# A change to a kernel

A Trainium2 kernel in Tile for eight cores. Each change is traced through the code before it is run; then its result is given, and at the end why.

## The inputs

From the reference program:

~~~python
kernel_name = 'mk_hybrid_d1_jaxref_r8_1b6fe1'
~~~

The reference program's inputs, by name, type and shape, before any split over the cores:

~~~text
L0_attn_a_hidden_states: bfloat16 [8, 256, 256]
L0_attn_a_q_a_w: bfloat16 [192, 256]
L0_attn_a_q_a_ln_w: bfloat16 [192]
L0_attn_a_q_a_ln_b: bfloat16 [192]
L0_attn_a_q_b_w: bfloat16 [2048, 192]
L0_attn_a_q_rope_w: bfloat16 [1024, 192]
L0_attn_a_kv_a_w: bfloat16 [128, 256]
L0_attn_a_kv_a_ln_w: bfloat16 [64]
L0_attn_a_kv_a_ln_b: bfloat16 [64]
L0_attn_a_kv_b_w: bfloat16 [4096, 64]
L0_attn_a_o_w: bfloat16 [256, 2048]
L0_attn_b_W_in: bfloat16 [1024, 256]
L0_attn_b_conv_w: bfloat16 [512, 512]
L0_attn_b_W_x: bfloat16 [160, 512]
L0_attn_b_W_dt: bfloat16 [512, 128]
L0_attn_b_b_dt: bfloat16 [512]
L0_attn_b_D: bfloat16 [512]
L0_attn_b_W_out: bfloat16 [256, 512]
L0_ffn_gate_cp: bfloat16 [2033]
L0_ffn_up_cp: bfloat16 [2033]
L0_ffn_down_cp: bfloat16 [2033]
~~~

## The kernel

This version passes the check below.

~~~python
import math
import ml_dtypes
import numpy as np
import concourse.bass as bass
from concourse import mybir
from concourse.masks import make_identity
F32 = mybir.dt.float32
BF = mybir.dt.bfloat16
AF = mybir.ActivationFunctionType
ALU = mybir.AluOpType
NCORES = 8
NT = 8
N_CP = 2033
N_SAMPLES = 262144
EPS = 1e-5
SCALE = 1.0 / math.sqrt(192.0)
ALLAX = ("core_a", "core_b", "hbm")
def input_shard_spec():
    return {
        "L0_attn_a_hidden_states": (ALLAX, None, None),
        "L0_attn_a_q_b_w": (ALLAX, None),
        "L0_attn_a_q_rope_w": (ALLAX, None),
        "L0_attn_a_kv_b_w": (ALLAX, None),
        "L0_attn_a_o_w": (None, ALLAX),
        "L0_attn_b_W_in": (None, "hbm"),
        "L0_attn_b_conv_w": (("core_a", "core_b"), None),
        "L0_attn_b_D": (("core_a", "core_b"),),
        "L0_attn_b_W_out": (ALLAX, None),
    }
def _spline_table():
    t = np.linspace(0.0, N_CP - 1.0, N_SAMPLES, dtype=np.float64)
    i = np.clip(np.floor(t).astype(np.int64), 0, N_CP - 2)
    f = (t - i).astype(np.float32).astype(np.float64)
    f2, f3 = f * f, f * f * f
    w = [0.5 * (-f + 2 * f2 - f3), 0.5 * (2 - 5 * f2 + 3 * f3), 0.5 * (f + 4 * f2 - 3 * f3), 0.5 * (-f2 + f3)]
    n = np.arange(N_SAMPLES)
    row, col = n // 256, n % 256
    core, p = row // 128, row % 128
    beta = np.zeros((NCORES, 128, NT, 256), np.float64)
    for k in range(4):
        idx = np.clip(i + k - 1, 0, N_CP - 1)
        tap = idx - (254 * core + 2 * p - 3)
        assert tap.min() >= 0 and tap.max() < NT
        np.add.at(beta, (core, p, tap, col), w[k])
    return beta.reshape(NCORES * 128, NT * 256).astype(ml_dtypes.bfloat16)
def _rope_tables():
    inv = 1.0 / 10000.0 ** (np.arange(0, 64, 2, dtype=np.float32) / 64)
    fr = np.outer(np.arange(256, dtype=np.float32), inv)
    emb = np.concatenate([fr, fr], -1)
    cos, sin = np.cos(emb), np.sin(emb)
    sgn = np.concatenate([-np.ones(32), np.ones(32)])
    ssin = sin * sgn
    cq = np.concatenate([cos.T, cos.T], 0)
    sq = np.concatenate([ssin.T, ssin.T], 0)
    ck = np.concatenate([cos[:128], cos[128:]], 1)
    sk = np.concatenate([ssin[:128], ssin[128:]], 1)
    bf = ml_dtypes.bfloat16
    return np.concatenate([cq, sq], 1).astype(bf), np.concatenate([ck, sk], 1).astype(bf)
def _run(streams):
    live = list(streams)
    while live:
        live.sort(key=lambda st: st[0])
        dt = next(live[0][1], None)
        if dt is None:
            live.pop(0)
        else:
            live[0][0] += dt
def kernel(tc, ins, outs):
    nc = tc.nc
    I = {k.replace("L0_", ""): v for k, v in ins.items()}
    out = outs[0]
    V, S, G, T = nc.vector, nc.scalar, nc.gpsimd, nc.tensor
    ENG = mybir.EngineType
    beta_d = nc.inline_tensor(_spline_table(), name="beta_tab")
    rq_np, rk_np = _rope_tables()
    ropeq_d = nc.inline_tensor(rq_np, name="ropeq_tab")
    ropek_d = nc.inline_tensor(rk_np, name="ropek_tab")
    zero_d = nc.inline_tensor(np.zeros((4, 15), ml_dtypes.bfloat16), name="zero_tab")
    cpd = nc.dram_tensor("cp_pad", [3 * 2048 + 15], BF)
    with tc.sbuf_pool(name="wp", bufs=1) as W, tc.sbuf_pool(name="wk", bufs=2) as K, \
            tc.psum_pool(name="ps", bufs=1) as PS, tc.manual_schedule():
        def st(shape, dt, name):
            return W.tile(shape, dt, name=name)
        def bank(i, dt=F32):
            return PS.tile([128, 512] if dt == F32 else [128, 1024], dt, name="b%d" % i, tag="b%d" % i, bufs=1)
        rs_ = st([96, 2, 256], BF, "rs")
        ra = st([96, 8, 512], BF, "ra")
        qs = st([96, 2, 128], BF, "qs")
        qa = st([96, 8, 256], BF, "qa")
        vs = st([128, 256], BF, "vs")
        va = st([128, 8, 256], BF, "va")
        fs = st([128, 768], BF, "fs")
        fa = st([128, 8, 768], BF, "fa")
        bs = st([128, 384], BF, "bs")
        ba = st([128, 8, 384], BF, "ba")
        os_ = st([128, 2, 256], BF, "os")
        oa = [st([128, 8, 256], BF, "oa%d" % b) for b in range(2)]
        x = st([128, 2, 256], BF, "x")
        qbw = st([128, 2, 192], BF, "qbw")
        kvbw = st([128, 4, 64], BF, "kvbw")
        qrw = st([128, 192], BF, "qrw")
        qaw = st([96, 2, 256], BF, "qaw")
        kvaw = st([128, 256], BF, "kvaw")
        ropek = st([128, 256], BF, "ropek")
        ow = st([128, 2, 256], BF, "ow")
        qlw = st([96, 2], BF, "qlw")
        qlb = st([96, 2], BF, "qlb")
        klw = st([128, 1], BF, "klw")
        klb = st([128, 1], BF, "klb")
        cw = st([128, 3, NT], BF, "cw")
        beta = st([128, NT, 256], BF, "beta")
        wix = st([128, 4, 128], BF, "wix")
        wiz = st([128, 128], BF, "wiz")
        cvw = st([128, 512], BF, "cvw")
        wo = st([32, 512], BF, "wo")
        dvec = st([128, 1], BF, "dvec")
        ropeq = st([128, 512], BF, "ropeq")
        nc.sync.dma_start(out=x[:], in_=I["attn_a_hidden_states"][0].rearrange("(b p) h -> p b h", p=128))
        nc.sync.dma_start(out=qrw[:], in_=I["attn_a_q_rope_w"][:, :])
        nc.sync.dma_start(out=qbw[:], in_=I["attn_a_q_b_w"].rearrange("(h d) l -> d h l", d=128))
        nc.sync.dma_start(out=kvbw[:], in_=I["attn_a_kv_b_w"].rearrange("(h d) l -> d h l", d=128))
        nc.sync.dma_start(out=qaw[:], in_=I["attn_a_q_a_w"].rearrange("(c p) h -> p c h", p=96))
        nc.sync.dma_start(out=kvaw[:], in_=I["attn_a_kv_a_w"][:, :])
        nc.sync.dma_start(out=ow[:], in_=I["attn_a_o_w"].rearrange("(c p) d -> p c d", p=128))
        nc.sync.dma_start(out=ropek[:], in_=ropek_d[:, :])
        pid = nc.sync.partition_id()
        with nc.allow_non_contiguous_dma(reason="per-partition norm vectors"):
            nc.sync.dma_start(out=qlw[:], in_=I["attn_a_q_a_ln_w"].rearrange("(c p) -> p c", p=96))
            nc.sync.dma_start(out=qlb[:], in_=I["attn_a_q_a_ln_b"].rearrange("(c p) -> p c", p=96))
        ident = st([128, 128], BF, "ident")
        make_identity(nc, ident[:])
        for m, nm in enumerate(("ffn_gate_cp", "ffn_up_cp", "ffn_down_cp")):
            G.dma_start(out=cpd[15 + 2048 * m:15 + 2048 * m + N_CP].rearrange("(o n) -> o n", o=1), in_=I[nm].rearrange("(o n) -> o n", o=1))
        G.dma_start(out=bass.AP(cpd, 0, [[2048, 4], [1, 15]]), in_=zero_d[:, :])
        nc.sync.dma_start(out=cw[:], in_=bass.AP(cpd, pid * 254 + 12, [[2, 128], [2048, 3], [1, NT]]))
        nc.sync.dma_start(out=ropeq[:], in_=ropeq_d[:, :])
        nc.sync.dma_start(out=beta[:], in_=beta_d[bass.ds(pid * 128, 128), :].rearrange("p (j h) -> p j h", j=NT))
        nc.sync.dma_start(out=cvw[:], in_=I["attn_b_conv_w"][:, :])
        nc.sync.dma_start(out=wiz[:], in_=I["attn_b_W_in"][bass.ds((pid // 2) * 128 + 512, 128), :])
        nc.sync.dma_start(out=wix[:], in_=I["attn_b_W_in"][0:512, :].rearrange("(c p) h -> p c h", p=128))
        mhalf = st([128, 1], F32, "mhalf")
        V.memset(mhalf[:], -0.5)
        epst = st([128, 1], F32, "epst")
        V.memset(epst[:], EPS)
        ones = st([128, 1], F32, "ones")
        V.memset(ones[:], 1.0)
        kle = st([128, 4], F32, "kle")
        V.memset(kle[:, 0:1], 1.0)
        V.memset(kle[:, 1:2], 0.0)
        V.memset(kle[:, 2:3], 1.0)
        V.memset(kle[:, 3:4], 0.0)
        qlf = st([96, 4], F32, "qlf")
        warm = st([128, 1], F32, "warm")
        S.activation(warm[:], ones[:], AF.Sqrt, bias=epst[:])
        perm = st([128, 256], BF, "perm")
        for h in range(2):
            V.tensor_copy(perm[:, h * 64:h * 64 + 64], ident[:, (1 - h) * 64:(1 - h) * 64 + 64])
            for u in range(2):
                d0, s0 = 128 + h * 64 + u * 32, (1 - h) * 64 + (1 - u) * 32
                V.tensor_copy(perm[:, d0:d0 + 32], ident[:, s0:s0 + 32])
        def rstd_pow(mv):
            ve = K.tile([128, 1], F32, name="ve")
            V.tensor_scalar(ve[:], mv[:, 1:2], EPS, None, op0=ALU.add)
            rs = K.tile([128, 1], F32, name="rs")
            G.tensor_tensor(rs[:], ve[:], mhalf[:], op=ALU.pow)
            return rs
        def rstd_sqrt(mv, n):
            sd = K.tile([128, n], F32, name="sd%d" % n)
            S.activation(sd[:], mv[:, :, 1], AF.Sqrt, bias=epst[:])
            rs = K.tile([128, n], F32, name="rq%d" % n)
            V.reciprocal(rs[:], sd[:])
            return rs
        def stats(src, dst):
            s6 = K.tile([128, 6], F32, name="s6")
            V.bn_stats(s6[:], src)
            V.bn_aggr(dst, s6[:])
        with tc.collective(replica_groups=[list(range(NCORES))],
                           shared_outs=[qa[:], va[:], fa[:], ba[:], oa[0][:], oa[1][:], ra[:]], sems=7) as cc:
            def bcast(i, dst, src):
                inc = cc.remote_dma_broadcast_einops(dst, src, remote_sem=cc.sems[i], repeat="R p f -> S p R f")
                cc.wait_inc(cc.sems[i], inc, acquire=[dst])
            def busy(n):
                pz = bank(7)
                for _ in range(n):
                    T.matmul(pz[:], lhsT=ident[:], rhs=x[:].rearrange("p b h -> p (b h)"), start=True, stop=True)
            pr = bank(4, BF)
            for c in range(2):
                for k in range(2):
                    T.transpose(pr[0:96, c * 256 + k * 128:c * 256 + k * 128 + 128], qrw[:, c * 96:c * 96 + 96], perm[:, k * 128:k * 128 + 128])
            S.activation(rs_[:].rearrange("p c f -> p (c f)"), pr[0:96, 0:512], AF.Copy)
            bcast(6, ra[:], rs_[:].rearrange("p c f -> p (c f)"))
            mvx = st([128, 2, 2], F32, "mvx")
            rx = st([128, 2], F32, "rx")
            sx = st([128, 2], F32, "sx")
            for b in range(2):
                stats(x[:, b, :], mvx[:, b, :])
                S.activation(sx[:, b:b + 1], mvx[:, b, 1:2], AF.Sqrt, bias=epst[:])
            pa = bank(3)
            for c in range(2):
                for h in range(2):
                    T.matmul(pa[0:96, c * 128 + h * 64:c * 128 + h * 64 + 64], lhsT=qbw[:, h, c * 96:c * 96 + 96],
                             rhs=kvbw[:, 2 * h, :], start=True, stop=True)
            S.activation(qs[:].rearrange("p c f -> p (c f)"), pa[0:96, 0:256], AF.Copy)
            bcast(0, qa[:], qs[:].rearrange("p c f -> p (c f)"))
            G.dma_start(out=klw[0:64, :], in_=I["attn_a_kv_a_ln_w"].rearrange("(p o) -> p o", o=1))
            G.dma_start(out=klb[0:64, :], in_=I["attn_a_kv_a_ln_b"].rearrange("(p o) -> p o", o=1))
            G.dma_start(out=dvec[:], in_=I["attn_b_D"].rearrange("(p o) -> p o", o=1))
            G.dma_start(out=wo[:], in_=I["attn_b_W_out"][:, :])
            xn = st([128, 2, 256], BF, "xn")
            for b in range(2):
                V.reciprocal(rx[:, b:b + 1], sx[:, b:b + 1])
                V.tensor_scalar(xn[:, b, :], x[:, b, :], mvx[:, b, 0:1], rx[:, b:b + 1], op0=ALU.subtract, op1=ALU.mult)
            pw = bank(0, BF)
            wat = st([128, 2, 320], BF, "wat")
            for hb in range(2):
                for c in range(2):
                    T.transpose(pw[:, hb * 320 + c * 96:hb * 320 + c * 96 + 96], qaw[:, c, hb * 128:hb * 128 + 128], ident[0:96, 0:96])
                T.transpose(pw[:, hb * 320 + 192:hb * 320 + 320], kvaw[:, hb * 128:hb * 128 + 128], ident[:])
            S.activation(wat[:].rearrange("p a b -> p (a b)"), pw[:, 0:640], AF.Copy)
            xt = st([128, 2, 256], BF, "xt")
            for b in range(2):
                px = bank(5 + b, BF)
                for hb in range(2):
                    T.transpose(px[:, hb * 128:hb * 128 + 128], xn[:, b, hb * 128:hb * 128 + 128], ident[:])
                V.tensor_copy(xt[:, :, b * 128:b * 128 + 128], px[:, 0:256].rearrange("p (a s) -> p a s", a=2))
            qn = st([128, 2, 192], BF, "qn")
            kc = st([128, 2, 193], BF, "kc")
            V.memset(kc[:, :, 192:193], 1.0)
            V.tensor_copy(qlf[:, 0:2], qlw[:])
            V.tensor_copy(qlf[:, 2:4], qlb[:])
            mvq = st([128, 2, 2], F32, "mvq")
            mvk = st([128, 2, 2], F32, "mvk")
            plk = bank(2)
            plq = bank(1)
            plq1 = bank(4)
            for b in range(2):
                for hb in range(2):
                    T.matmul((plq, plq1)[b][:, 0:192], lhsT=xt[:, hb, b * 128:b * 128 + 128], rhs=wat[:, hb, 0:192], start=(hb == 0), stop=(hb == 1))
            for b in range(2):
                for hb in range(2):
                    T.matmul(plk[:, b * 128:b * 128 + 128], lhsT=xt[:, hb, b * 128:b * 128 + 128], rhs=wat[:, hb, 192:320], start=(hb == 0), stop=(hb == 1))
            pr2 = bank(3, BF)
            for h in range(2):
                for c in range(2):
                    T.transpose(pr2[:, h * 256 + c * 128:h * 256 + c * 128 + 128], ow[:, c, h * 128:h * 128 + 128], ident[:])
            busy(5)
            for b in range(2):
                stats((plq, plq1)[b][:, 0:192], mvq[:, b, :])
            sq = K.tile([128, 2], F32, name="sdq")
            S.activation(sq[:], mvq[:, :, 1], AF.Sqrt, bias=epst[:])
            for b in range(2):
                stats(plk[:, b * 128:b * 128 + 64], mvk[:, b, :])
            sk_ = K.tile([128, 2], F32, name="sdk")
            S.activation(sk_[:], mvk[:, :, 1], AF.Sqrt, bias=epst[:])
            rq = K.tile([128, 2], F32, name="rqq")
            V.reciprocal(rq[:], sq[:])
            nmq = K.tile([128, 1], F32, name="nmq")
            V.scalar_tensor_tensor(out=nmq[:], in0=mvq[:, 1, 0:1], scalar=-1.0, in1=rq[:, 1:2], op0=ALU.mult, op1=ALU.mult)
            S.activation(qn[:, 1, :], plq1[:, 0:192], AF.Identity, scale=rq[:, 1:2], bias=nmq[:])
            V.tensor_scalar(qn[:, 0, :], plq[:, 0:192], mvq[:, 0, 0:1], rq[:, 0:1], op0=ALU.subtract, op1=ALU.mult)
            pq = [bank(6, BF), bank(0, BF)]
            for b in (1, 0):
                for c in range(2):
                    T.transpose(pq[c][0:96, b * 128:b * 128 + 128], qn[:, b, c * 96:c * 96 + 96], ident[:])
            rk = K.tile([128, 2], F32, name="rqk")
            V.reciprocal(rk[:], sk_[:])
            nmk = K.tile([128, 2], F32, name="nmk")
            V.scalar_tensor_tensor(out=nmk[:], in0=mvk[:, :, 0], scalar=-1.0, in1=rk[:], op0=ALU.mult, op1=ALU.mult)
            for b in range(2):
                S.activation(kc[:, b, 128:192], plk[:, b * 128:b * 128 + 64], AF.Identity, scale=rk[:, b:b + 1], bias=nmk[:, b:b + 1])
            owt = st([128, 2, 256], BF, "owt")
            qt = st([96, 2, 256], BF, "qt")
            V.tensor_scalar(qt[:, 0, :], pq[0][0:96, 0:256], qlf[:, 0:1], qlf[:, 2:3], op0=ALU.mult, op1=ALU.add)
            S.activation(qt[:, 1, :], pq[1][0:96, 0:256], AF.Identity, scale=qlf[:, 1:2], bias=qlf[:, 3:4])
            S.activation(kc[:, :, 0:64], kc[:, :, 128:192], AF.Copy)
            busy(2)
            ck = ropek[:, 0:128].rearrange("p (b d) -> p b d", b=2)
            sk = ropek[:, 128:256].rearrange("p (b d) -> p b d", b=2)
            pkv = plk[:, 0:256].rearrange("p (b d) -> p b d", b=2)
            k1 = K.tile([128, 2, 64], BF, name="k1")
            k2 = K.tile([128, 2, 64], BF, name="k2")
            V.tensor_tensor(k1[:], pkv[:, :, 64:128], ck, op=ALU.mult)
            V.tensor_tensor(k2[:, :, 0:32], pkv[:, :, 96:128], sk[:, :, 0:32], op=ALU.mult)
            V.tensor_tensor(k2[:, :, 32:64], pkv[:, :, 64:96], sk[:, :, 32:64], op=ALU.mult)
            V.tensor_tensor(kc[:, :, 64:128], k1[:], k2[:], op=ALU.add)
            for e in range(2):
                h = slice(64 * e, 64 * e + 64)
                for i, v in enumerate((klw, klb)):
                    V.tensor_copy(kle[h, 2 * e + i:2 * e + i + 1], v[0:64, :])
            for v in (klw, klb):
                V.tensor_copy(v[64:128, :], v[0:64, :])
            dg = st([128, NT, 3, 128], BF, "dg")
            cwb = st([128, NT * 3], BF, "cwb")
            G.tensor_copy(cwb[:].rearrange("p (j m) -> p j m", m=3), cw[:].rearrange("p m j -> p j m"))
            G.affine_select(out=dg[:].rearrange("p j m r -> p (j m) r"),
                            in_=cwb[:].unsqueeze(2).to_broadcast([128, NT * 3, 128]),
                            compare_op=ALU.is_equal, fill=0.0, base=0, pattern=[[0, NT * 3], [-1, 128]], channel_multiplier=1)
            kt = st([128, 2, 256], BF, "kt")
            def keys_t():
                pk = [bank(6, BF), bank(5, BF)]
                for e in range(2):
                    for b in range(2):
                        T.transpose(pk[e][:, b * 128:b * 128 + 128], kc[:, b, e * 64:e * 64 + 128], ident[:])
                V.tensor_scalar(kt[:, 0, :], pk[0][:, 0:256], kle[:, 0:1], kle[:, 1:2], op0=ALU.mult, op1=ALU.add)
                S.activation(kt[:, 1, :], pk[1][:, 0:256], AF.Identity, scale=kle[:, 2:3], bias=kle[:, 3:4])
            def prep_v():
                S.activation(owt[:].rearrange("p a b -> p (a b)"), pr2[:, 0:512], AF.Copy)
                pv = bank(5)
                for h in range(2):
                    T.matmul(pv[h * 64:h * 64 + 64, 0:256], lhsT=kvbw[:, 2 * h + 1, :], rhs=owt[:, h, :], start=True, stop=True)
                S.activation(vs[:], pv[:, 0:256], AF.Copy)
                bcast(1, va[:], vs[:])
            def prep_b():
                cvd = st([128, 512], BF, "cvd")
                V.tensor_scalar(cvd[:], cvw[:], dvec[:, 0:1], None, op0=ALU.mult)
                pc = bank(0, BF)
                for k in range(4):
                    T.transpose(pc[:, k * 128:k * 128 + 128], cvd[:, k * 128:k * 128 + 128], ident[:])
                T.transpose(pc[:, 512:640], wiz[:], ident[:])
                for k in range(4):
                    T.transpose(pc[:, 640 + k * 32:640 + k * 32 + 32], wo[:, k * 128:k * 128 + 128], ident[0:32, 0:32])
                cvt = st([128, 4, 128], BF, "cvt")
                V.tensor_copy(cvt[:].rearrange("p a b -> p (a b)"), pc[:, 0:512])
                V.tensor_copy(bs[:, 128:384], pc[:, 512:768])
                yield
                pm = bank(2)
                for k in range(4):
                    T.matmul(pm[:, 0:128], lhsT=wix[:, k, :], rhs=cvt[:, k, :], start=(k == 0), stop=(k == 3))
                V.tensor_copy(bs[:, 0:128], pm[:, 0:128])
                bcast(3, ba[:], bs[:])
                yield
            def prep_f():
                for hb in range(2):
                    pf = bank(7)
                    for j in range(NT):
                        T.matmul(pf[:, 0:384], lhsT=beta[:, j, hb * 128:hb * 128 + 128], rhs=dg[:, j, :, :].rearrange("p m r -> p (m r)"),
                                 start=(j == 0), stop=(j == NT - 1))
                        if j == 3:
                            yield
                    S.activation(fs[:, hb * 384:hb * 384 + 256], pf[:, 0:256], AF.Copy)
                    S.activation(fs[:, hb * 384 + 256:hb * 384 + 384].rearrange("p (q d) -> p q d", q=4),
                                 pf[:, 256:384].rearrange("p (d q) -> p q d", q=4), AF.Copy)
                    if hb == 1:
                        bcast(2, fa[:], fs[:])
                    yield
            qav = qa[:].rearrange("p r (c f) -> p r c f", c=2)
            rav = ra[:].rearrange("p r (c f) -> p r c f", c=2)
            qe = st([128, 8, 256], BF, "qe")
            qo = st([128, 8, 256], BF, "qo")
            ctxT = st([128, 8, 256], BF, "ctxT")
            rcs = st([128, 32], F32, "rcs")
            x1 = st([128, 2, 256], F32, "x1")
            x2 = st([128, 2, 256], F32, "x2")
            x3 = st([128, 2, 256], F32, "x3")
            cosb = ropeq[:, 0:256].unsqueeze(1).to_broadcast([128, 2, 256])
            sinb = ropeq[:, 256:512].unsqueeze(1).to_broadcast([128, 2, 256])
            v2 = lambda t: t.rearrange("p (u s) -> p u s", u=2)
            def q_mm(d, k):
                p_ = bank(k)
                for u in range(2):
                    for c in range(2):
                        T.matmul(p_[:, u * 256:u * 256 + 256], lhsT=(qav[:, 2 * d + u, c, :], rav[:, 2 * d + u, c, 0:128], rav[:, 2 * d + u, c, 128:256])[k], rhs=qt[:, c, :],
                                 start=(c == 0), stop=(c == 1))
                return p_
            def q_abs(d):
                p_ = q_mm(d, 0)
                g2 = slice(2 * d, 2 * d + 2)
                S.activation(qe[0:64, g2, :], v2(p_[0:64, :]), AF.Copy)
                S.activation(qo[64:128, g2, :], v2(p_[64:128, :]), AF.Copy)
            def q_rope(d, eng, between=None):
                g2 = slice(2 * d, 2 * d + 2)
                ts = []
                for k, tab in ((1, cosb), (2, sinb)):
                    p_ = q_mm(d, k)
                    t_ = K.tile([128, 2, 256], BF, name="t%d" % k)
                    V.tensor_tensor(t_[:], v2(p_[:]), tab, op=ALU.mult)
                    ts.append(t_)
                    if between is not None:
                        between[k - 1]()
                eng.tensor_tensor(qo[0:64, g2, :], ts[0][0:64], ts[1][0:64], op=ALU.add)
                eng.tensor_tensor(qe[64:128, g2, :], ts[0][64:128], ts[1][64:128], op=ALU.add)
            def scores(p):
                pts = []
                for e in range(2):
                    ps_ = bank(3 + e)
                    for kb in range(2):
                        T.matmul(ps_[:, kb * 256:kb * 256 + 256], lhsT=kt[:, e, kb * 128:kb * 128 + 128], rhs=(qe, qo)[e][:, p, :], start=True, stop=True)
                    pt_ = K.tile([128, 2, 256], BF, name="pt", bufs=6)
                    S.activation(pt_[:].rearrange("p a b -> p (a b)"), ps_[:], AF.Exp, scale=SCALE)
                    pts.append(pt_)
                return pts
            def pvals(p, pts):
                pc_ = bank(5)
                for e in range(2):
                    for qb in range(2):
                        o0 = (qb * 2 + e) * 65
                        for kb in range(2):
                            T.matmul(pc_[:, o0:o0 + 65], lhsT=pts[e][:, kb, qb * 128:qb * 128 + 128], rhs=kc[:, kb, 128:193], start=(kb == 0), stop=(kb == 1))
                pcv = pc_[:, 0:260].rearrange("p (g f) -> p g f", f=65)
                rc = rcs[:, 4 * p:4 * p + 4].unsqueeze(2)
                V.reciprocal(rc, pcv[:, :, 64:65])
                cx = K.tile([128, 4, 64], BF, name="cx", bufs=3)
                V.tensor_tensor(cx[:], pcv[:, :, 0:64], rc.to_broadcast([128, 4, 64]), op=ALU.mult)
                return cx
            def ctx_t(p, cx):
                px_ = bank(6, BF)
                cxf = cx[:].rearrange("p g f -> p (g f)")
                for qb in range(2):
                    T.transpose(px_[:, qb * 128:qb * 128 + 128], cxf[:, qb * 128:qb * 128 + 128], ident[:])
                dst = ctxT[:, p, :] if isinstance(p, int) else ctxT[:, p, :].rearrange("p o q -> p (o q)")
                V.tensor_scalar(dst, px_[:, 0:256], klw[:, 0:1], klb[:, 0:1], op0=ALU.mult, op1=ALU.add)
            def o_mm(po, p):
                for b in range(2):
                    T.matmul(po[b][:, 0:256], lhsT=ctxT[:, p, b * 128:b * 128 + 128], rhs=va[:, p, :], start=(p == 0), stop=(p == 7))
            def x1_add(po, b):
                V.tensor_tensor(x1[:, b, :], po[b][:, 0:256], x[:, b, :], op=ALU.add)
            def attention():
                q_rope(0, V, [lambda: q_abs(0), keys_t])
                S.activation(warm[:], ones[:], AF.Exp)
                q_rope(1, G)
                prep_v()
                pb_, pf_ = prep_b(), prep_f()
                pts, cxs = {}, {}
                po = None
                for p in range(11):
                    d = p // 2 + 2
                    if p < 8:
                        pts[p] = scores(p)
                    if p == 0:
                        q_abs(1)
                    if d < 4:
                        if p % 2 == 0:
                            q_rope(d, G)
                        else:
                            q_abs(d)
                    if 1 <= p < 5:
                        next(pf_)
                    if 1 <= p <= 8:
                        cxs[p - 1] = pvals(p - 1, pts.pop(p - 1))
                    if p == 8:
                        S.activation(warm[:], ones[:], AF.Silu)
                    if p in (6, 7):
                        next(pb_)
                    if 2 <= p <= 9:
                        ctx_t(p - 2, cxs.pop(p - 2))
                    if p == 5:
                        po = [bank(7), bank(1)]
                        o_mm(po, 0)
                        o_mm(po, 1)
                    if p >= 5:
                        o_mm(po, p - 3)
                return po
            def attention_max():
                with tc.For_i(0, 8) as p:
                    pcx = bank(5)
                    for e in range(2):
                        for qb in range(2):
                            ps_ = bank(3)
                            T.matmul(ps_[:, 0:256], lhsT=(qe, qo)[e][:, bass.ds(p, 1), qb * 128:qb * 128 + 128].rearrange("p o q -> p (o q)"), rhs=kt[:, e, :], start=True, stop=True)
                            mx = K.tile([128, 1], F32, name="mx")
                            V.reduce_max(mx[:], ps_[:, 0:256], axis=mybir.AxisListType.X)
                            nm = K.tile([128, 1], F32, name="nm")
                            V.tensor_scalar(nm[:], mx[:], -SCALE, None, op0=ALU.mult)
                            pe = K.tile([128, 256], BF, name="pe")
                            S.activation(pe[:], ps_[:, 0:256], AF.Exp, scale=SCALE, bias=nm[:])
                            pp = bank(4, BF)
                            for kb in range(2):
                                T.transpose(pp[:, kb * 128:kb * 128 + 128], pe[:, kb * 128:kb * 128 + 128], ident[:])
                            pet = K.tile([128, 256], BF, name="pet")
                            V.tensor_copy(pet[:], pp[:, 0:256])
                            o0 = (qb * 2 + e) * 65
                            for kb in range(2):
                                T.matmul(pcx[:, o0:o0 + 65], lhsT=pet[:, kb * 128:kb * 128 + 128], rhs=kc[:, kb, 128:193], start=(kb == 0), stop=(kb == 1))
                    pcv = pcx[:, 0:260].rearrange("p (g f) -> p g f", f=65)
                    rc = K.tile([128, 4], F32, name="rcm")
                    V.reciprocal(rc[:].unsqueeze(2), pcv[:, :, 64:65])
                    cx = K.tile([128, 4, 64], BF, name="cx", bufs=3)
                    V.tensor_tensor(cx[:], pcv[:, :, 0:64], rc[:].unsqueeze(2).to_broadcast([128, 4, 64]), op=ALU.mult)
                    ctx_t(bass.ds(p, 1), cx)
                po = [bank(7), bank(1)]
                for p in range(8):
                    o_mm(po, p)
                for b in range(2):
                    x1_add(po, b)
            fav = fa[:].rearrange("p r (b f) -> p r b f", b=2)
            bav = ba[:].rearrange("p r (k f) -> p r k f", k=3)
            BANKS = ((6, 3, 0, 1), (5, 4, 2, 7))
            hts = [st([128, 2, 128], BF, "ht%d" % b) for b in range(2)]
            its = [st([128, 8, 128], BF, "it%d" % b) for b in range(2)]
            def norm(b, xin, plain):
                mv = K.tile([128, 1, 2], F32, name="mv")
                stats(xin[:, b, :], mv[:, 0, :])
                yield 0.5
                rs = rstd_sqrt(mv, 1) if plain else rstd_pow(mv[:, 0, :])
                yield 0.65
                xn_ = K.tile([128, 256], BF, name="xnb")
                V.tensor_scalar(xn_[:], xin[:, b, :], mv[:, 0, 0:1], rs[:, 0:1], op0=ALU.subtract, op1=ALU.mult)
                yield 0.35
                pt = bank(BANKS[b][0], BF)
                for hb in range(2):
                    T.transpose(pt[:, hb * 128:hb * 128 + 128], xn_[:, hb * 128:hb * 128 + 128], ident[:])
                yield 0.3
                S.activation(hts[b][:], pt[:, 0:256].rearrange("p (a s) -> p a s", a=2), AF.Copy)
                yield 0.4
            def gated(b, xin, xout, nblk, gate_l, up_l, down_r):
                ht, it_ = hts[b], its[b]
                tb, gb, ub, db = BANKS[b]
                def proj(bk, wl, j):
                    p_ = bank(bk)
                    for u in range(4):
                        for hb in range(2):
                            T.matmul(p_[:, u * 128:u * 128 + 128], lhsT=wl(j + u, hb), rhs=ht[:, hb, :], start=(hb == 0), stop=(hb == 1))
                    return p_
                def act(pg, pu, j):
                    sg = K.tile([128, 512], BF, name="sg", bufs=4)
                    S.activation(sg[:], pg[:], AF.Silu)
                    yield 0.5
                    V.tensor_tensor(it_[:, j:j + 4, :].rearrange("p a b -> p (a b)"), pu[:], sg[:], op=ALU.mult)
                n4 = nblk // 4
                pgs, pus = [None] * n4, [None] * n4
                pgs[0] = proj(gb, gate_l, 0)
                yield 0.45
                pus[0] = proj(ub, up_l, 0)
                yield from act(pgs[0], pus[0], 0)
                if n4 > 1:
                    pgs[1] = proj(tb, gate_l, 4)
                    yield 0.45
                    pus[1] = proj(gb, up_l, 4)
                    yield from act(pgs[1], pus[1], 4)
                pd = bank(db)
                for j in range(nblk):
                    if j == nblk - 4:
                        yield 0.6
                    T.matmul(pd[:, 0:256], lhsT=it_[:, j, :], rhs=down_r(j), start=(j == 0), stop=(j == nblk - 1))
                yield 0.6
                V.tensor_tensor(xout, pd[:, 0:256], xin[:, b, :], op=ALU.add)
                yield 0.4
            def ffn(b, xin, xout):
                yield from gated(b, xin, xout, 8,
                                 lambda j, hb: fav[:, j, hb, 0:128],
                                 lambda j, hb: fav[:, j, hb, 128:256],
                                 lambda j: fav[:, :, j % 2, 256 + (j // 2) * 32:256 + (j // 2) * 32 + 32])
            def mixer(b):
                yield from gated(b, x2, x3[:, b, :], 4,
                                 lambda j, hb: bav[:, 2 * j + hb, 1, :],
                                 lambda j, hb: bav[:, 2 * j + hb, 0, :],
                                 lambda j: bav[:, :, 2, j * 32:j * 32 + 32])
            def final(b):
                yield from norm(b, x3, False)
                yield from ffn(b, x3, os_[:, b, :])
                bcast(4 + b, oa[b][:], os_[:, b, :])
                nc.sync.dma_start(out=out[:, b * 128:b * 128 + 128, :].rearrange("r p h -> p r h"), in_=oa[b][:])
            def before(b, plain):
                yield from norm(b, x1, plain)
                yield from ffn(b, x1, x2[:, b, :])
                yield from norm(b, x2, plain)
                if b == 0:
                    yield from mixer(0)
                if plain:
                    S.activation(warm[:], ones[:], AF.Silu)
            def after(b):
                if b == 1:
                    yield from mixer(1)
                yield from final(b)
            flag = st([1, 1], mybir.dt.int32, "flag")
            regs = []
            def check():
                m = st([128, 4], F32, "m")
                V.tensor_reduce(m[:, 0:1], rcs[:], axis=mybir.AxisListType.X, op=ALU.max)
                V.tensor_reduce(m[:, 1:2], rcs[:], axis=mybir.AxisListType.X, op=ALU.min)
                V.tensor_scalar(m[:, 2:3], m[:, 0:1], 1e30, None, op0=ALU.is_gt)
                V.tensor_scalar(m[:, 3:4], m[:, 1:2], 1e-30, None, op0=ALU.is_lt)
                yield 0.5
                pb = bank(7)
                T.matmul(pb[0:1, 0:2], lhsT=ones[:], rhs=m[:, 2:4], start=True, stop=True)
                yield 0.3
                fsum = st([1, 1], F32, "fsum")
                V.tensor_reduce(fsum[:], pb[0:1, 0:2], axis=mybir.AxisListType.X, op=ALU.add)
                V.tensor_copy(flag[:], fsum[:])
                yield 3.5
                regs.append(nc.values_load(flag[:], min_val=0, max_val=256))
            po = attention()
            def first(b):
                x1_add(po, b)
                yield 0.35
                yield from before(b, False)
            _run([[0.0, first(0)], [2.7, first(1)], [0.9, check()]])
            with tc.If(regs[0] > 0):
                attention_max()
                for b in range(2):
                    _run([[0.0, before(b, True)]])
            _run([[0.0, after(0)], [0.0, after(1)]])
~~~

## The check

Each version is built for the chip and then run in the instruction-level simulator with its race detector on. The run must end, and the outputs must be finite and agree with the reference within bounds. A version can fail by a data race, a semaphore race, a deadlock, NaN or inf, wrong values, a read of memory that it has not written, or a refusal by the build. The simulator fills memory that was never written with NaN and refuses most reads of bytes that still belong to an earlier tile. Tile gives a tile its slot at its first write; tiles of one tag take their slots in the order in which the code first writes them, while other ready work may be reordered; a deadlock over slots is found when the kernel is built.

## Change 1, to the kernel above

~~~diff
--- before.py
+++ after.py
@@ -121,12 +121,12 @@
         nc.sync.dma_start(out=kvbw[:], in_=I["attn_a_kv_b_w"].rearrange("(h d) l -> d h l", d=128))
         nc.sync.dma_start(out=qaw[:], in_=I["attn_a_q_a_w"].rearrange("(c p) h -> p c h", p=96))
         nc.sync.dma_start(out=kvaw[:], in_=I["attn_a_kv_a_w"][:, :])
-        nc.sync.dma_start(out=ow[:], in_=I["attn_a_o_w"].rearrange("(c p) d -> p c d", p=128))
-        nc.sync.dma_start(out=ropek[:], in_=ropek_d[:, :])
-        pid = nc.sync.partition_id()
         with nc.allow_non_contiguous_dma(reason="per-partition norm vectors"):
             nc.sync.dma_start(out=qlw[:], in_=I["attn_a_q_a_ln_w"].rearrange("(c p) -> p c", p=96))
             nc.sync.dma_start(out=qlb[:], in_=I["attn_a_q_a_ln_b"].rearrange("(c p) -> p c", p=96))
+        pid = nc.sync.partition_id()
+        nc.sync.dma_start(out=ropek[:], in_=ropek_d[:, :])
+        nc.sync.dma_start(out=ow[:], in_=I["attn_a_o_w"].rearrange("(c p) d -> p c d", p=128))
         ident = st([128, 128], BF, "ident")
         make_identity(nc, ident[:])
         for m, nm in enumerate(("ffn_gate_cp", "ffn_up_cp", "ffn_down_cp")):
@@ -180,7 +180,7 @@
                 inc = cc.remote_dma_broadcast_einops(dst, src, remote_sem=cc.sems[i], repeat="R p f -> S p R f")
                 cc.wait_inc(cc.sems[i], inc, acquire=[dst])
             def busy(n):
-                pz = bank(7)
+                pz = bank(3)
                 for _ in range(n):
                     T.matmul(pz[:], lhsT=ident[:], rhs=x[:].rearrange("p b h -> p (b h)"), start=True, stop=True)
             pr = bank(4, BF)
@@ -239,11 +239,11 @@
             for b in range(2):
                 for hb in range(2):
                     T.matmul(plk[:, b * 128:b * 128 + 128], lhsT=xt[:, hb, b * 128:b * 128 + 128], rhs=wat[:, hb, 192:320], start=(hb == 0), stop=(hb == 1))
-            pr2 = bank(3, BF)
+            pr2 = bank(7, BF)
             for h in range(2):
                 for c in range(2):
                     T.transpose(pr2[:, h * 256 + c * 128:h * 256 + c * 128 + 128], ow[:, c, h * 128:h * 128 + 128], ident[:])
-            busy(5)
+            busy(4)
             for b in range(2):
                 stats((plq, plq1)[b][:, 0:192], mvq[:, b, :])
             sq = K.tile([128, 2], F32, name="sdq")
@@ -273,6 +273,7 @@
             V.tensor_scalar(qt[:, 0, :], pq[0][0:96, 0:256], qlf[:, 0:1], qlf[:, 2:3], op0=ALU.mult, op1=ALU.add)
             S.activation(qt[:, 1, :], pq[1][0:96, 0:256], AF.Identity, scale=qlf[:, 1:2], bias=qlf[:, 3:4])
             S.activation(kc[:, :, 0:64], kc[:, :, 128:192], AF.Copy)
+            S.activation(warm[:], ones[:], AF.Exp)
             busy(2)
             ck = ropek[:, 0:128].rearrange("p (b d) -> p b d", b=2)
             sk = ropek[:, 128:256].rearrange("p (b d) -> p b d", b=2)
@@ -287,8 +288,6 @@
                 h = slice(64 * e, 64 * e + 64)
                 for i, v in enumerate((klw, klb)):
                     V.tensor_copy(kle[h, 2 * e + i:2 * e + i + 1], v[0:64, :])
-            for v in (klw, klb):
-                V.tensor_copy(v[64:128, :], v[0:64, :])
             dg = st([128, NT, 3, 128], BF, "dg")
             cwb = st([128, NT * 3], BF, "cwb")
             G.tensor_copy(cwb[:].rearrange("p (j m) -> p j m", m=3), cw[:].rearrange("p m j -> p j m"))
@@ -303,32 +302,39 @@
                         T.transpose(pk[e][:, b * 128:b * 128 + 128], kc[:, b, e * 64:e * 64 + 128], ident[:])
                 V.tensor_scalar(kt[:, 0, :], pk[0][:, 0:256], kle[:, 0:1], kle[:, 1:2], op0=ALU.mult, op1=ALU.add)
                 S.activation(kt[:, 1, :], pk[1][:, 0:256], AF.Identity, scale=kle[:, 2:3], bias=kle[:, 3:4])
+                for v in (klw, klb):
+                    V.tensor_copy(v[64:128, :], v[0:64, :])
             def prep_v():
                 S.activation(owt[:].rearrange("p a b -> p (a b)"), pr2[:, 0:512], AF.Copy)
+                yield
                 pv = bank(5)
                 for h in range(2):
                     T.matmul(pv[h * 64:h * 64 + 64, 0:256], lhsT=kvbw[:, 2 * h + 1, :], rhs=owt[:, h, :], start=True, stop=True)
                 S.activation(vs[:], pv[:, 0:256], AF.Copy)
                 bcast(1, va[:], vs[:])
+                yield
+            cvd = st([128, 512], BF, "cvd")
+            def cvd_mul():
+                V.tensor_scalar(cvd[:], cvw[:], dvec[:, 0:1], None, op0=ALU.mult)
             def prep_b():
-                cvd = st([128, 512], BF, "cvd")
-                V.tensor_scalar(cvd[:], cvw[:], dvec[:, 0:1], None, op0=ALU.mult)
-                pc = bank(0, BF)
+                pc = bank(4, BF)
                 for k in range(4):
                     T.transpose(pc[:, k * 128:k * 128 + 128], cvd[:, k * 128:k * 128 + 128], ident[:])
                 T.transpose(pc[:, 512:640], wiz[:], ident[:])
                 for k in range(4):
                     T.transpose(pc[:, 640 + k * 32:640 + k * 32 + 32], wo[:, k * 128:k * 128 + 128], ident[0:32, 0:32])
                 cvt = st([128, 4, 128], BF, "cvt")
-                V.tensor_copy(cvt[:].rearrange("p a b -> p (a b)"), pc[:, 0:512])
-                V.tensor_copy(bs[:, 128:384], pc[:, 512:768])
-                yield
+                S.activation(cvt[:].rearrange("p a b -> p (a b)"), pc[:, 0:512], AF.Copy)
+                S.activation(bs[:, 128:384], pc[:, 512:768], AF.Copy)
+                busy(3)
+                yield 0.9
                 pm = bank(2)
                 for k in range(4):
                     T.matmul(pm[:, 0:128], lhsT=wix[:, k, :], rhs=cvt[:, k, :], start=(k == 0), stop=(k == 3))
-                V.tensor_copy(bs[:, 0:128], pm[:, 0:128])
+                S.activation(bs[:, 0:128], pm[:, 0:128], AF.Copy)
                 bcast(3, ba[:], bs[:])
-                yield
+                busy(3)
+                yield 0.1
             def prep_f():
                 for hb in range(2):
                     pf = bank(7)
@@ -349,9 +355,6 @@
             qo = st([128, 8, 256], BF, "qo")
             ctxT = st([128, 8, 256], BF, "ctxT")
             rcs = st([128, 32], F32, "rcs")
-            x1 = st([128, 2, 256], F32, "x1")
-            x2 = st([128, 2, 256], F32, "x2")
-            x3 = st([128, 2, 256], F32, "x3")
             cosb = ropeq[:, 0:256].unsqueeze(1).to_broadcast([128, 2, 256])
             sinb = ropeq[:, 256:512].unsqueeze(1).to_broadcast([128, 2, 256])
             v2 = lambda t: t.rearrange("p (u s) -> p u s", u=2)
@@ -409,47 +412,53 @@
                     T.transpose(px_[:, qb * 128:qb * 128 + 128], cxf[:, qb * 128:qb * 128 + 128], ident[:])
                 dst = ctxT[:, p, :] if isinstance(p, int) else ctxT[:, p, :].rearrange("p o q -> p (o q)")
                 V.tensor_scalar(dst, px_[:, 0:256], klw[:, 0:1], klb[:, 0:1], op0=ALU.mult, op1=ALU.add)
-            def o_mm(po, p):
+            res = []
+            def res_start():
+                res[:] = res or [bank(7), bank(1)]
                 for b in range(2):
-                    T.matmul(po[b][:, 0:256], lhsT=ctxT[:, p, b * 128:b * 128 + 128], rhs=va[:, p, :], start=(p == 0), stop=(p == 7))
-            def x1_add(po, b):
-                V.tensor_tensor(x1[:, b, :], po[b][:, 0:256], x[:, b, :], op=ALU.add)
+                    T.matmul(res[b][:, 0:256], lhsT=ident[:], rhs=x[:, b, :], start=True, stop=False)
+            def o_mm(p):
+                for b in range(2):
+                    T.matmul(res[b][:, 0:256], lhsT=ctxT[:, p, b * 128:b * 128 + 128], rhs=va[:, p, :], start=False, stop=(p == 7))
             def attention():
                 q_rope(0, V, [lambda: q_abs(0), keys_t])
-                S.activation(warm[:], ones[:], AF.Exp)
                 q_rope(1, G)
-                prep_v()
-                pb_, pf_ = prep_b(), prep_f()
+                pf_, pv_ = prep_f(), prep_v()
+                next(pv_)
                 pts, cxs = {}, {}
-                po = None
                 for p in range(11):
                     d = p // 2 + 2
                     if p < 8:
                         pts[p] = scores(p)
                     if p == 0:
                         q_abs(1)
+                    if p == 1:
+                        next(pv_)
                     if d < 4:
                         if p % 2 == 0:
                             q_rope(d, G)
                         else:
                             q_abs(d)
-                    if 1 <= p < 5:
-                        next(pf_)
                     if 1 <= p <= 8:
                         cxs[p - 1] = pvals(p - 1, pts.pop(p - 1))
+                    if 2 <= p < 6:
+                        next(pf_)
                     if p == 8:
                         S.activation(warm[:], ones[:], AF.Silu)
-                    if p in (6, 7):
-                        next(pb_)
                     if 2 <= p <= 9:
                         ctx_t(p - 2, cxs.pop(p - 2))
-                    if p == 5:
-                        po = [bank(7), bank(1)]
-                        o_mm(po, 0)
-                        o_mm(po, 1)
-                    if p >= 5:
-                        o_mm(po, p - 3)
-                return po
+                    if p == 4:
+                        cvd_mul()
+                    if p == 6:
+                        res_start()
+                        o_mm(0)
+                        o_mm(1)
+                    if p == 7:
+                        o_mm(2)
+                        o_mm(3)
+                    if p > 7:
+                        o_mm(p - 4)
+                o_mm(7)
             def attention_max():
                 with tc.For_i(0, 8) as p:
                     pcx = bank(5)
@@ -477,83 +486,79 @@
                     cx = K.tile([128, 4, 64], BF, name="cx", bufs=3)
                     V.tensor_tensor(cx[:], pcv[:, :, 0:64], rc[:].unsqueeze(2).to_broadcast([128, 4, 64]), op=ALU.mult)
                     ctx_t(bass.ds(p, 1), cx)
-                po = [bank(7), bank(1)]
+                res_start()
                 for p in range(8):
-                    o_mm(po, p)
-                for b in range(2):
-                    x1_add(po, b)
+                    o_mm(p)
             fav = fa[:].rearrange("p r (b f) -> p r b f", b=2)
             bav = ba[:].rearrange("p r (k f) -> p r k f", k=3)
-            BANKS = ((6, 3, 0, 1), (5, 4, 2, 7))
+            BANKS = ((6, 3, 0), (5, 4, 2))
             hts = [st([128, 2, 128], BF, "ht%d" % b) for b in range(2)]
             its = [st([128, 8, 128], BF, "it%d" % b) for b in range(2)]
-            def norm(b, xin, plain):
+            def norm(b, plain):
+                src = res[b][:, 0:256]
                 mv = K.tile([128, 1, 2], F32, name="mv")
-                stats(xin[:, b, :], mv[:, 0, :])
-                yield 0.5
+                stats(src, mv[:, 0, :])
+                yield 0.6
                 rs = rstd_sqrt(mv, 1) if plain else rstd_pow(mv[:, 0, :])
-                yield 0.65
+                yield 0.85
                 xn_ = K.tile([128, 256], BF, name="xnb")
-                V.tensor_scalar(xn_[:], xin[:, b, :], mv[:, 0, 0:1], rs[:, 0:1], op0=ALU.subtract, op1=ALU.mult)
-                yield 0.35
+                V.tensor_scalar(xn_[:], src, mv[:, 0, 0:1], rs[:, 0:1], op0=ALU.subtract, op1=ALU.mult)
+                yield 0.45
                 pt = bank(BANKS[b][0], BF)
                 for hb in range(2):
                     T.transpose(pt[:, hb * 128:hb * 128 + 128], xn_[:, hb * 128:hb * 128 + 128], ident[:])
                 yield 0.3
                 S.activation(hts[b][:], pt[:, 0:256].rearrange("p (a s) -> p a s", a=2), AF.Copy)
                 yield 0.4
-            def gated(b, xin, xout, nblk, gate_l, up_l, down_r):
+            def gated(b, nblk, gate_l, up_l, down_r):
                 ht, it_ = hts[b], its[b]
-                tb, gb, ub, db = BANKS[b]
-                def proj(bk, wl, j):
-                    p_ = bank(bk)
-                    for u in range(4):
+                turn = [0]
+                def proj(wl, j):
+                    p_ = bank(BANKS[b][(turn[0] + 1) % 3])
+                    turn[0] += 1
+                    for u in range(2):
                         for hb in range(2):
                             T.matmul(p_[:, u * 128:u * 128 + 128], lhsT=wl(j + u, hb), rhs=ht[:, hb, :], start=(hb == 0), stop=(hb == 1))
                     return p_
-                def act(pg, pu, j):
-                    sg = K.tile([128, 512], BF, name="sg", bufs=4)
-                    S.activation(sg[:], pg[:], AF.Silu)
-                    yield 0.5
-                    V.tensor_tensor(it_[:, j:j + 4, :].rearrange("p a b -> p (a b)"), pu[:], sg[:], op=ALU.mult)
-                n4 = nblk // 4
-                pgs, pus = [None] * n4, [None] * n4
-                pgs[0] = proj(gb, gate_l, 0)
-                yield 0.45
-                pus[0] = proj(ub, up_l, 0)
-                yield from act(pgs[0], pus[0], 0)
-                if n4 > 1:
-                    pgs[1] = proj(tb, gate_l, 4)
-                    yield 0.45
-                    pus[1] = proj(gb, up_l, 4)
-                    yield from act(pgs[1], pus[1], 4)
-                pd = bank(db)
-                for j in range(nblk):
-                    if j == nblk - 4:
-                        yield 0.6
-                    T.matmul(pd[:, 0:256], lhsT=it_[:, j, :], rhs=down_r(j), start=(j == 0), stop=(j == nblk - 1))
-                yield 0.6
-                V.tensor_tensor(xout, pd[:, 0:256], xin[:, b, :], op=ALU.add)
+                def down(j):
+                    for u in range(2):
+                        T.matmul(res[b][:, 0:256], lhsT=it_[:, j + u, :], rhs=down_r(j + u), start=False, stop=(j + u == nblk - 1), skip_group_check=True)
+                for j in range(0, nblk, 2):
+                    pg = proj(gate_l, j)
+                    yield 0.27
+                    sg = K.tile([128, 256], BF, name="sg", bufs=4)
+                    S.activation(sg[:], pg[:, 0:256], AF.Silu)
+                    pu = proj(up_l, j)
+                    if j >= 4:
+                        down(j - 4)
+                    yield 0.27
+                    V.tensor_tensor(it_[:, j:j + 2, :].rearrange("p a b -> p (a b)"), pu[:, 0:256], sg[:], op=ALU.mult)
+                yield 0.15
+                if nblk > 2:
+                    down(nblk - 4)
                 yield 0.4
-            def ffn(b, xin, xout):
-                yield from gated(b, xin, xout, 8,
+                down(nblk - 2)
+                yield 0.35
+            def ffn(b):
+                yield from gated(b, 8,
                                  lambda j, hb: fav[:, j, hb, 0:128],
                                  lambda j, hb: fav[:, j, hb, 128:256],
                                  lambda j: fav[:, :, j % 2, 256 + (j // 2) * 32:256 + (j // 2) * 32 + 32])
             def mixer(b):
-                yield from gated(b, x2, x3[:, b, :], 4,
+                yield from gated(b, 4,
                                  lambda j, hb: bav[:, 2 * j + hb, 1, :],
                                  lambda j, hb: bav[:, 2 * j + hb, 0, :],
                                  lambda j: bav[:, :, 2, j * 32:j * 32 + 32])
             def final(b):
-                yield from norm(b, x3, False)
-                yield from ffn(b, x3, os_[:, b, :])
+                yield from norm(b, False)
+                yield from ffn(b)
+                V.tensor_copy(os_[:, b, :], res[b][:, 0:256])
                 bcast(4 + b, oa[b][:], os_[:, b, :])
                 nc.sync.dma_start(out=out[:, b * 128:b * 128 + 128, :].rearrange("r p h -> p r h"), in_=oa[b][:])
             def before(b, plain):
-                yield from norm(b, x1, plain)
-                yield from ffn(b, x1, x2[:, b, :])
-                yield from norm(b, x2, plain)
+                yield from norm(b, plain)
+                yield from ffn(b)
+                yield from norm(b, plain)
                 if b == 0:
                     yield from mixer(0)
                 if plain:
@@ -571,20 +576,16 @@
                 V.tensor_scalar(m[:, 2:3], m[:, 0:1], 1e30, None, op0=ALU.is_gt)
                 V.tensor_scalar(m[:, 3:4], m[:, 1:2], 1e-30, None, op0=ALU.is_lt)
                 yield 0.5
-                pb = bank(7)
+                pb = bank(0)
                 T.matmul(pb[0:1, 0:2], lhsT=ones[:], rhs=m[:, 2:4], start=True, stop=True)
                 yield 0.3
                 fsum = st([1, 1], F32, "fsum")
                 V.tensor_reduce(fsum[:], pb[0:1, 0:2], axis=mybir.AxisListType.X, op=ALU.add)
                 V.tensor_copy(flag[:], fsum[:])
-                yield 3.5
+                yield 2.0
                 regs.append(nc.values_load(flag[:], min_val=0, max_val=256))
-            po = attention()
-            def first(b):
-                x1_add(po, b)
-                yield 0.35
-                yield from before(b, False)
-            _run([[0.0, first(0)], [2.7, first(1)], [0.9, check()]])
+            attention()
+            _run([[0.0, before(0, False)], [2.6, before(1, False)], [0.05, prep_b()], [1.3, check()]])
             with tc.If(regs[0] > 0):
                 attention_max()
                 for b in range(2):
~~~

### Trace

1. The diff, in order.
- Sync loads: `ow`, `ropek` and `partition_id` move behind `qlw`/`qlb`.
- `busy` moves from bank 7 to bank 3, `pr2` from bank 3 to bank 7, and `busy(5)` becomes `busy(4)`.
- The Exp warm-up moves ahead of `busy(2)`.
- The `klw`/`klb` upper-half copies move into `keys_t`.
- `prep_v` becomes a two-stage generator. `cvd` leaves `prep_b`, whose `pc` goes from bank 0 to bank 4, with ScalarE copies and `busy(3)` twice.
- `x1`, `x2`, `x3` go. `res` (banks 7 and 1) holds the residual.
- The `attention` order changes.
- `norm` reads `res[b]`. `gated` rotates three banks and adds into `res[b]` with `start=False`.
- `check` uses bank 0, and `prep_b` joins `_run`.

2. Loads. `pid` is first used in the `cw` load, still below its new line. `ow` and `ropek` keep their names and are consumed later, by the `pr2` transposes and `ck`/`sk`. Tile waits on the actual tile, so queue order carries nothing here.

3. Early banks. Bank 3: `pa` is read by the `qs` copy, then `busy(4)` and `busy(2)` write it, then `scores(0)`. Bank 7: `pr2` is written and read by the `owt` copy at `next(pv_)` before the loop; `prep_f` first takes bank 7 at p=2. Each older tile has its last reader earlier in the code, so no slot cycle arises.

4. Are the `klw` upper halves ready? `keys_t` is `between[1]` of `q_rope(0, ...)`. The first whole-tile read is in `ctx_t(0)` at p=2. `kle` copies only `v[0:64, :]`, loaded by DMA. Both reads follow their writes.

5. `prep_v`: the first `next` writes `owt`; the second, at p=1, writes `pv` in bank 5. Bank 5's previous tile is `pk[1]`, consumed in `keys_t`; the next is `pvals(0)`, later in the same trip, after the `vs` copy. `va` is acquired at p=1, and its first reader is `o_mm(0)` at p=6.

6. `prep_f`: four `next` calls at p=2,3,4,5. Trip 2 runs hb=0 to j=3, trip 3 finishes hb=0, trip 4 starts hb=1, and trip 5 copies it and issues `bcast(2, ...)`. All four yields are reached, and `fa` has its source. Bank 7 is free when `res_start` comes at p=6.

7. Does bank 1 have a later owner than `res[1]`? `q_rope` uses `bank(1)` under `d < 4`, so p=0 gives d=2 and p=2 gives d=3; p=3 runs `q_abs(3)` in bank 0. At p=6 nothing asks for bank 1 again, and no later line names bank 7 or bank 1 except the `res or [...]` expression, which reuses the existing pair.

8. Accumulation of heads. p=6: 0,1; p=7: 2,3; p=8: 4; p=9: 5; p=10: 6; after the loop: 7. `ctx_t(p - 2)` has written 0..4 by p=6 and 7 at p=9. All eight enter once, each after its write.

9. Does the PSUM residual hold? `res_start` multiplies `ident` by `x[:, b, :]` with `start=True` over columns 0:256 on 128 partitions. The Trainium skill's PSUM page says this clears the bank's bits, overwrites, and sets the bits of the written columns; later matmuls without the flag add there. Every later write to these banks is `res`, columns 0:256, `start=False`, so no second clear happens outside the fallback branch. `stop=True` at head 7 does not clear bits by that page, so `down` still adds. VectorE reads do not change bits. The old sums x1, x2=x1+ffn, x3=x2+mixer and the last ffn are the same chain. Adding `x` through a bf16 identity gives `x` exactly.

10. The group check: `o_mm` continues an open group; `down` continues a closed one and carries `skip_group_check=True`. `norm` reads after `stop=True` of head 7, or of `j + u == nblk - 1`. No read falls between two `down` calls of one `gated`.

11. `_run`, first block, by hand. Time 0: A (`before(0)`) stats, next 0.6. 0.05: C (`prep_b`) writes `pc` in bank 4, two ScalarE reads, `busy(3)` in bank 3, next 0.95. 0.6: A pow, next 1.45. 0.95: C writes `pm` in bank 2, its read, `bcast(3, ...)`, `busy(3)`, next 1.05 and ends. 1.3: D (`check`). 1.45: A. 1.8: D writes `pb` in bank 0. 1.9: A writes `pt` in bank 6. 2.1: D reads `pb`, next 4.1. 2.2: A copies `hts[0]`. 2.6: B begins, and A's first gate takes bank 3. C has finished before either `gated` starts, and `pb` is read before A takes bank 0 at 2.87. No tile is replaced while a reader is still to be issued.

12. Does the rotation in `gated` replace a tile too soon? Stream 0, ffn: j=0 gate 3, up 0; j=2 gate 6, up 3; j=4 gate 0, up 6; j=6 gate 3, up 0. Up j=2 takes bank 3 after Silu j=0; gate j=4 takes bank 0 after the multiply of j=0; up j=4 takes 6 after Silu j=2; gate j=6 takes 3 after the multiply of j=2; up j=6 takes 0 after Silu j=4. Gate j=2 in bank 6 follows the `hts` copy of `pt`. Stream 1 has 5, 4, 2 alone.

13. Down projections: j=4 adds blocks 0,1; j=6 adds 2,3; the tail adds 4,5 then 6,7. For the mixer (4 blocks): the tail adds 0,1 and then 2,3. Every block is added once and follows its multiply into `it_`.

14. `prep_b` operands. `cvd` is written at p=4 by `cvd_mul` from loaded `cvw` and `dvec`, and read in the later block. `pc` ends at 640+128=768 of 1024 bf16 columns. Its readers are ScalarE, writing SBUF; ScalarE may read PSUM. `bs` is complete (0:128 and 128:384) before its broadcast, and `ba` is first read in `mixer(0)`, far later in A. Broadcast order stays 6, 0, 1, 2, 3, 4, 5, one semaphore each.

15. Rotating pool tags: `mv`, `ve`, `rs` and `xnb` have two slots and two streams. Norms alternate: A at 0, B at 2.6, A at about 5.66, B at about 8.26. At most two are live. `sg` has four slots and one live per stream.

16. Fallback branch: `res_start` writes the same tiles with `start=True`, then eight `o_mm` rebuild x1, and `before(b, True)` reruns ffn and, for b=0, the mixer. Banks 3, 4, 5 and 6 there have no pending reader. `after` then continues on `res`; stream 1 adds its mixer there once. `final` copies `res[b]` into `os_` with VectorE, which may read PSUM, before the broadcast.

17. Weighing. The riskiest new access is `down` adding into banks 7 and 1 long after their group closed, amid other `start=True` matmuls. It is closed because those go to banks 0, 2, 3, 4, 5 and 6, and by `start=False` with `skip_group_check=True`. Second is `busy(3)` in bank 3 beside stream 0, closed by C ending at 1.05. The remaining doubt lies in how the builder treats a PSUM tile kept across `tc.If`. The forecast is that the check will pass.

Verdict before the run: it passes the check (chance of passing: 87 in 100).

### Result

The version passed the check.

## Why change 1 passed

A near version read memory that it had not written, or went out of bounds:

~~~text
concourse.bass_interp.WorkerFailure: Worker process crashed during simulation: 2 (exit code 1), 3 (exit code 1), 4 (exit code 1), 5 (exit code 1), 7 (exit code 1), 8 (exit code 1)
Worker 2 raised RuntimeError: Attempt to read data for psum tensor b7_1043 (id: 104) accessed memory that's potentially conflicting with
- b7_635 (line 85, id: 56)
(The other workers' errors are in this exception's `raised`, and on stderr.)
~~~

From that version to this one:

~~~diff
--- before.py
+++ after.py
@@ -415,5 +415,5 @@
             res = []
             def res_start():
-                res[:] = [bank(7), bank(1)]
+                res[:] = res or [bank(7), bank(1)]
                 for b in range(2):
                     T.matmul(res[b][:, 0:256], lhsT=ident[:], rhs=x[:, b, :], start=True, stop=False)
~~~

The easiest place to break is the residual's trip across `with tc.If(regs[0] > 0):`. `res` is a Python list, so the `res_start()` call in `attention_max` assigns its entries while the kernel is built, whether or not the arm runs. Code after the arm (`norm`, `down`, `final` through `after`) then uses whatever tiles the list holds.

In the near version `res[:] = [bank(7), bank(1)]` made a second pair inside the arm. Their only first write is the `start=True` matmul there. If the arm is skipped, bank 7 still belongs to the first pair, which holds the real residual. The message fits: a read of `b7_1043` met memory still owned by `b7_635`. The message gives only the names, but the code settles which tiles they are. `bank(7)` is called once for `pr2`, twice in `prep_f` and once in each `res_start()` call, and the line that differs removes only the last of these. So `b7_1043` is the second residual tile, and `b7_635` is the first, the last tile written in bank 7 when the arm is skipped.

`res[:] = res or [bank(7), bank(1)]` makes the second call return the first pair. Skipped, it still holds the sum that `attention()` began and `before(b, False)` extended; taken, `start=True` rewrites the same tiles. The deciding rule comes from the message and the code: a tile read after a conditional must have been written on the path that skips it.

The kernel before the change also took new `po` tiles in the arm, but consumed them there through `x1_add` into SBUF tiles allocated outside.

On a chip. No chip run of this version is shown, and a pass in the simulator leaves that open.

The trace in hindsight. Step 7 decided it: the expression "reuses the existing pair". Step 16 adds that the fallback "writes the same tiles", which covers the taken arm. Neither follows the skipped arm, where a fresh pair would never have been written, so the reason was reached only in part. Recounted, the bank rotation, the `_run` times, the head and block counts and the `prep_f` trips agree with the code. Step 17 left open how the builder treats a PSUM tile kept across `tc.If`; the pass settles that for this kernel in the simulator. How the taken arm behaves is not shown by the output.

To carry over. When a value carried past a `tc.If` moves from SBUF tensors into PSUM tiles held in a Python list, check that the arm does not rebind the list to new tiles, and follow the later reads along the path that skips the arm.
